# A change to a kernel

A Trainium2 kernel in raw Bass. Each change is traced through the code before it is run; then its result is given, and at the end why.

## The inputs

From the reference program:

~~~python
kernel_name = 'mk_flamingo_gated_d2_seqx_r4_66d0e7'
~~~

The reference program's inputs, by name, type and shape:

~~~text
x: float32 [16, 128, 1024]
ctx_4096: float32 [16, 128, 1024]
mask_1x1xSxS2_bk0: bool [1, 1, 128, 128]
g_xattn: float32 [2]
g_ffn: float32 [2]
L0_xattn_Wq: float32 [512, 128]
L0_xattn_Wk: float32 [512, 128]
L0_xattn_Wv: float32 [512, 128]
L0_xattn_Wo: float32 [128, 512]
L0_xattn_bo: float32 [128]
L0_xattn_g: float32 [1, 128, 1]
L0_ffn_Wb: float32 [1024, 1024]
L0_ffn_bias: float32 [1024]
L0_ffn_Wr: float32 [8, 1024]
L0_ffn_A: float32 [8, 16, 1024]
L0_ffn_Bm: float32 [8, 1024, 16]
L1_xattn_Wq: float32 [1024, 4096]
L1_xattn_Wk: float32 [1024, 1024]
L1_xattn_Wv: float32 [1024, 1024]
L1_xattn_Wo: float32 [4096, 1024]
L1_ffn_weight: float32 [1024, 1024]
L1_ffn_bias: float32 [1024]
L1_ffn_gate_w: float32 [8, 1024]
L1_ffn_in_channel_scale: float32 [8, 1024]
L1_ffn_out_channel_scale: float32 [8, 1024]
~~~

## The kernel

This version passes the check below. Parts that the changes do not touch are left out, as marked.

~~~python
from contextlib import ExitStack
import math
import numpy as np
import concourse.bass as bass
from concourse import mybir
F32 = mybir.dt.float32
F32R = mybir.dt.float32r
U8 = mybir.dt.uint8
U32 = mybir.dt.uint32
ALU = mybir.AluOpType
ACT = mybir.ActivationFunctionType
AX = mybir.AxisListType
P = 128
BANK = 512
FIRST = 1
BATCH, SEQ, DM = 16, 128, 1024
KT = DM // P
EPS = 1e-5
FLOOR = 16512
class Arena:
    def __init__(self, nc, prefix, at):
        self.nc, self.prefix, self.at, self.begins = nc, prefix, at, {}
    def __call__(self, name, shape, dt=F32, over=None):
        at = self.at if over is None else self.begins[over]
        self.begins[name] = at
        if over is None:
            self.at = at + -(-4 * math.prod(shape[1:]) // 32) * 32
        return self.nc.alloc_sbuf_tensor_at(self.prefix + name, shape, dt, offset=at)
class Stage:
# ... lines 30 to 36 stand in the diff
    VW = 4
    VC = VW * HD
# ... lines 39 to 44 stand in the diff
        sems.append(nc.alloc_semaphore(name="c_" + name))
        return sems[-1]
    cx = {"raw": [], "lo": [], "hi": []}
    for g in range(NGRP):
        cx["lo"].append(sb(f"cx{g}_lo", [P, KT, BANK], F32R))
        cx["hi"].append(sb(f"cx{g}_hi", [P, KT, BANK], F32R))
        cx["raw"].append(sb(f"cx{g}_raw", [P, KT, BANK], over=f"cx{g}_lo"))
    wk = {"lo": sb("wk_lo", [P, KT, HD], F32R), "hi": sb("wk_hi", [P, KT, HD], F32R),
          "raw": sb("wk_raw", [P, KT, HD], over="wk_lo")}
    wv = {"lo": sb("wv_lo", [P, KT, VC], F32R), "hi": sb("wv_hi", [P, KT, VC], F32R),
          "raw": sb("wv_raw", [P, KT, VC], over="wv_lo")}
    k_sb = [sb(f"k{i}", [P, 2, BANK], F32R) for i in range(2)]
    k_raw = [sb(f"k_raw{i}", [P, 2, BANK], over=f"k{i}") for i in range(2)]
    v_sb = [sb(f"v{i}", [P, 2, VC], F32R) for i in range(2)]
    rot = sb("rot", [P, BANK])
    cos, sin = sb("cos", [P, SEQ]), sb("sin", [P, SEQ])
# ... lines 61 to 66 stand in the diff
    wv_land = [sem(f"wv_land{i}") for i in range(PIECES)]
    wk_land, table_in = sem("wk_land"), sem("table_in")
    cx_hi, cx_lo_dve, cx_lo_pool = sem("cx_hi"), sem("cx_lo_dve"), sem("cx_lo_pool")
    wk_hi, wk_lo, wv_hi = sem("wk_hi"), sem("wk_lo"), sem("wv_hi")
    wv_lo_dve, wv_lo_pool = sem("wv_lo_dve"), sem("wv_lo_pool")
    made, emptied = sem("made"), sem("emptied")
    v_hi, rot_done, k_hi, k_lo = sem("v_hi"), sem("rot_done"), sem("k_hi"), sem("k_lo")
# ... lines 74 to 79 stand in the diff
        return j * (PER_J + NGRP) + PER_J + g + 1
    def v_count(j, i):
        return j * PER_J + i + 1
    def k_count(j, g):
        return j * NGRP + g + 1
    def half(j):
        return j * PER_J // BATCH
# ... lines 87 to 90 left out
    def after(engine, done, count):
        if count > 0:
            engine.wait_ge(done, count)
# ... lines 94 to 97 left out
    def low(engine, buf, view):
        return engine.tensor_tensor(view(buf["lo"]), view(buf["raw"]), view(buf["hi"]).bitcast(F32), ALU.subtract)
    sp, pool, act, dve, pe = nc.sync, nc.gpsimd, nc.scalar, nc.vector, nc.tensor
    def load_cx(b):
        sp.dma_start(tokens(b)(cx["raw"]), ctxT[b]).then_inc(cx_land[b], 16)
    def load_wv(q):
        if q > 0:
            sp.wait_ge(made, made_v(q * NKV // 2 - 1, PER_J - 1))
        src = Wv.rearrange("(k p) (q n) -> q p k n", p=P, n=VC)[q]
        for i in range(PIECES):
            sp.dma_start(piece(i)(wv["raw"]), piece(i)(src)).then_inc(wv_land[i], 16)
# ... lines 109 to 113 left out
    def store_k(j, g):
        n = k_count(j, g)
        sp.wait_ge(k_lo, n)
        sp.dma_start(k_out[g * NKV + j], k_sb[n % 2][:, :, :].bitcast(F32)).then_inc(k_store[n % 2], 16)
    def store_v(j, i):
        n, b = v_count(j, i), batch(j, i)
        first = (b // NB) * NKV + VW * half(j)
        cols = slice((b % NB) * HD, (b % NB + 1) * HD)
        sp.wait_ge(emptied, made_v(j, i))
        for m in range(2):
# ... lines 124 to 130 stand in the diff
        act.wait_ge(cx_land[b], 16)
        round_hi(cx, tokens(b)).then_inc(cx_hi, 1)
    def wv_round(q):
# ... lines 134 to 139 left out
    def v_round(j, i):
# ... lines 141 to 143 left out
        A(v_sb[n % 2][:, 0, :], bank(made_v(j, i))[:, :], ACT.Copy).then_inc(v_hi, 1)
    def k_round(j, g):
        n = k_count(j, g)
        act.wait_ge(rot_done, n)
        A(k_sb[n % 2][:, 0, :], k_raw[n % 2][:, 1, :], ACT.Copy).then_inc(k_hi, 1)
    V = nc.vector
    def cx_low_dve(b):
        dve.wait_ge(cx_hi, b + 1)
        low(V, cx, tokens(b)).then_inc(cx_lo_dve, 1)
    def wk_low(j):
        dve.wait_ge(wk_hi, j + 1)
        low(V, wk, lambda t: t[:, :, :]).then_inc(wk_lo, 1)
    def wv_low_dve(q):
        for i in range(1, PIECES, 2):
            dve.wait_ge(wv_hi, PIECES * q + i + 1)
            low(V, wv, piece(i)).then_inc(wv_lo_dve, 1)
# ... lines 160 to 164 left out
    def rotate(j, g):
        n, u = k_count(j, g), made_k(j, g)
        src, mid, r = bank(u), P // 2, rot
# ... lines 168 to 175 left out
        V.tensor_tensor(by_batch(k_raw[n % 2][:, 1, :]), by_batch(src[:, :]), w(cos, 0, P), ALU.mult)
        after(dve, rot_done, n - 1)
        V.tensor_tensor(by_batch(r[mid:P, :]), by_batch(src[0:mid, :]), w(sin, 0, mid), ALU.mult)
# ... lines 179 to 184 stand in the diff
            low(G, wv, piece(i)).then_inc(wv_lo_pool, 1)
    def cx_low(b):
        pool.wait_ge(cx_hi, b + 1)
        low(G, cx, tokens(b)).then_inc(cx_lo_pool, 1)
    def finish_k(j, g):
# ... lines 190 to 192 left out
        G.tensor_tensor(t, t, rot[:, :], ALU.add).then_inc(rot_done, 1)
# ... lines 194 to 228 left out
    def run(early):
# ... lines 230 to 232 left out
        def _(_):
# ... lines 234 to 236 left out
            G.memset(ones[:, :], 1.0).then_inc(const_pool, 1)
            G.memset(ident[:, :], 0.0).then_inc(const_pool, 1)
            pool.wait_ge(const_pool, 2)
            G.affine_select(out=ident[:, :], in_=ident[:, :], compare_op=ALU.not_equal, fill=1.0,
                            base=0, pattern=[[-1, P]], channel_multiplier=1).then_inc(const_pool, 1)
# ... lines 242 to 249 stand in the diff
                        wv_low(1)
        @block.sync
        def _(_):
# ... lines 253 to 255 left out
                load_cx(b)
            load_wk(0)
            for dst, src in ((cos, cos_t), (sin, sin_t), (m8, mask)):
# ... lines 259 to 274 stand in the diff
                sp.wait_ge(k_store[i], 16 * NKV * NGRP // 2)
                sp.wait_ge(v_store[i], 32 * NKV * PER_J // 2)
        @block.scalar
        def _(_):
            cx_round(0)
            wv_round(0)
            for b in range(1, 4):
                cx_round(b)
            wk_round(0)
# ... lines 284 to 289 stand in the diff
                    if j > 0 and i == 0:
# ... lines 291 to 296 stand in the diff
                        wv_round(1)
        @block.vector
        def _(_):
# ... lines 300 to 305 left out
            def mask_tables():
# ... lines 307 to 311 left out
                V.tensor_tensor(cos_q[:, :], cos[:, :], sees[:, :], ALU.mult).then_inc(const_dve, 1)
                V.tensor_tensor(sin_q[:, :], sin[:, :], sees[:, :], ALU.mult).then_inc(const_dve, 1)
# ... lines 314 to 335 left out
        def _(_):
            for j in range(NKV):
                if j == 1:
                    pe.wait_ge(const_dve, 1)
                    pe.wait_ge(const_pool, 3)
# ... lines 341 to 350 left out
def linear_attention_moe_stage(nc, banks, pairs, x_in, c_in, cT_in, WqT, WkT, Wv, WoT, bo, g_norm, gate_x, gate_f, WbT, bias, AT, WrT,
# ... lines 352 to 358 left out
    sb = Arena(nc, "a_", FLOOR)
    def sem(name):
        sems.append(nc.alloc_semaphore(name="a_" + name))
        return sems[-1]
# ... lines 363 to 365 left out
    raw, lo, hi = {}, {}, {}
    def split(n):
        lo[n] = sb(n + "_lo", shapes[n], F32R)
        hi[n] = sb(n + "_hi", shapes[n], F32R)
        raw[n] = sb(n + "_f", shapes[n], over=n + "_lo")
# ... lines 371 to 379 left out
    part = {n: {"hi": hi[n], "lo": lo[n]} for n in shapes}
    wq, wk, wb, cc, xn, xT = (part[n] for n in ("wq", "wk", "wb", "cc", "xn", "xT"))
# ... lines 382 to 399 left out
    gate_sb = sb("gate", [P, 1])
    tgf, tgx, gn = sb("tgf", [P, 1]), sb("tgx", [P, 1]), sb("gn", [P, 1])
    x3, x2_, x1_ = (sb(f"x{i}", [P, DM]) for i in (3, 2, 1))
# ... lines 403 to 422 left out
    LN = {n: {k: sem(f"ln_{n}_{k}") for k in ("moments", "mean", "rstd", "done")} for n in ("x", "1", "2")}
    xn_hi_done, xn_lo_done, c_hi_done, c_lo_done = (sem(n) for n in ("xn_hi", "xn_lo", "c_hi", "c_lo"))
# ... lines 425 to 439 left out
    for u, unit in enumerate(in_turn):
# ... lines 441 to 446 left out
    def after(engine, done, count):
        if count > 0:
            engine.wait_ge(done, count)
    def steps(step):
        for s in range(-1, BATCH + 3 + 1):
            step(s)
# ... lines 453 to 458 left out
    def half(i):
        return slice(i * BANK, (i + 1) * BANK)
    def quad(i):
        return slice(4 * i, 4 * i + 4)
    sp, pool, act, dve, pe = nc.sync, nc.gpsimd, nc.scalar, nc.vector, nc.tensor
    def load_x(b, early=False):
        if exists(b) and (b > 0 or early):
            after(sp, x_store[b % 4], 16 * (b // 4))
            after(sp, LN["2"]["done"], b - 3)
            sp.dma_start(x_sb[b % 4][:, :], x_in[b]).then_inc(x_land[b % 4], 16)
    def load_c(b, early=False):
# ... lines 470 to 472 left out
    def load_ct(b, early=False):
# ... lines 474 to 476 left out
    def store_x(b):
        if exists(b):
            sp.wait_ge(x2_done, b + 1)
            sp.dma_start(x_out[b], x_sb[b % 4][:, :]).then_inc(x_store[b % 4], 16)
# ... lines 481 to 494 left out
    def load_wqk():
        sp.dma_start(raw["wk"][:, :], WkT).then_inc(wqk_in, 16)
        sp.dma_start(raw["wq"][:, :], WqT).then_inc(wqk_in, 16)
    TT = nc.gpsimd.tensor_tensor
    def low(n, at=lambda t: t):
        return TT(at(lo[n]), at(raw[n]), at(hi[n]).bitcast(F32), ALU.subtract)
# ... lines 501 to 507 left out
    def rstd_x(b, early=False):
# ... lines 509 to 516 left out
    def c_lo(b, early=False):
        if exists(b) and (b > 0 or early):
            pool.wait_ge(c_hi_done, b + 1)
            low("cc", lambda t: t[:, :]).then_inc(c_lo_done, 1)
    def xn_lo(b, early=False):
        if exists(b) and (b > 0 or early):
            pool.wait_ge(xn_hi_done, b + 1)
            low("xn", lambda t: t[:, :]).then_inc(xn_lo_done, 1)
    def x_lo(b):
        if exists(b):
            pool.wait_ge(xT_hi, b + 1)
            pool.wait_ge(turned["h"], b + 1)
            low("xT", lambda t: t[:, :, :]).then_inc(xT_lo, 1)
# ... lines 530 to 549 left out
    def add_bias(b):
        if exists(b):
            pool.wait_ge(LN["1"]["done"], b + 1)
# ... lines 553 to 569 left out
    A = nc.scalar.activation
    def keep(kind, b, r, dst):
        unit = (kind, b, r)
# ... lines 573 to 636 left out
    def xn_hi(b, early=False):
# ... lines 638 to 641 left out
    def c_hi(b, early=False):
# ... lines 643 to 670 left out
    def moments_x(b, early=False):
# ... lines 672 to 674 left out
    def aggregate_x(b, early=False):
        if exists(b) and (b > 0 or early):
            aggregate("x", b)
    def normal_x(b, early=False):
# ... lines 679 to 812 left out
    def turn(kind, b, r, src):
        unit = (kind, b, r)
        if unit in bank_free:
# ... lines 816 to 922 left out
        load_x(0, early=True)
        load_vo()
        load_c(0, early=True)
        load_ct(0, early=True)
    def first_pool():
        constants()
        rstd_x(0, early=True)
    def first_low():
        wqk_low()
        xn_lo(0, early=True)
    def first_moments():
        moments_x(0, early=True)
        aggregate_x(0, early=True)
    early = {"sync": (first_loads, load_wqk),
             "act": (lambda: c_hi(0, early=True), wqk_hi_parts, lambda: xn_hi(0, early=True)),
             "dve": (first_moments, lambda: normal_x(0, early=True)),
             "pool": (first_pool, lambda: c_lo(0, early=True), first_low)}
    def run(spent, next_stage):
# ... lines 941 to 998 left out
        def _(_):
            step(-1)
            for dst, src in ((gn, g_norm), (tgx, gate_x), (gate_sb, gate_f), (bo_row, bo), (tgb, bias), (prio_sb, prio),
                             (bm, BmT)):
                sp.dma_start(dst[:, :], src).then_inc(const_in, 16)
            sp.dma_start(ar[:, :, 0:ER], AT).then_inc(const_in, 16)
            sp.dma_start(ar[:, :, ER:ER + NE], WrT).then_inc(const_in, 16)
            for k in range(KT):
                sp.dma_start(raw["wb"][:, k, :], WbT[k * P:(k + 1) * P, :]).then_inc(wb_in[k // 4], 16)
# ... lines 1008 to 1022 left out
        def _(_):
            def step(s):
                if s == 0:
                    act.wait_ge(avo_made, 1)
                    A(avo[:, :, :], blocks(p_k[:, :], H), ACT.Copy).then_inc(avo_out, 1)
                if s == 1:
                    act.wait_ge(const_in, 16 * 9)
                    A(tgx[:, :], tgx[:, :], ACT.Tanh).then_inc(gates, 1)
                    A(tgf[:, :], gate_sb[:, :], ACT.Tanh).then_inc(gates, 1)
# ... lines 1032 to 1154 left out
        def _(_):
# ... lines 1156 to 1216 left out
                n_turn(s - 2, 1)
                k_project(s + 1, 2)
            steps(step)
# ... lines 1220 to 1226 stand in the diff
    NGRP = BATCH // NB
    CAP = 30.0
    SCALE = 0.08838834764831845 / CAP
    NR = G
    NU = NB * (DM // BANK)
    HALVES = 2
    sb = Arena(nc, "g_", FLOOR)
    def sem(name):
        return nc.alloc_semaphore(name="g_" + name)
    def split(n, shape):
        lo, hi = sb(n + "_lo", shape, F32R), sb(n + "_hi", shape, F32R)
        return {"lo": lo, "hi": hi, "raw": sb(n + "_raw", shape, over=n + "_lo")}
    wq, xn = split("wq", [P, KT, G * HD]), split("xn", [P, KT, BANK])
# ... lines 1240 to 1243 left out
    rot_b, rsum = sb("rot_b", [P, BANK]), sb("rsum", [P, BANK])
    ones, ones_r = sb("ones", [P, P]), sb("ones_r", [P, P], F32R)
    wo, at = split("wo", [P, G, DM]), split("at", [P, G, BANK])
    res, tg = sb("res", [P, NB, DM]), sb("tg", [P, 1])
    k = {"hi": k_sb[:, 0, :], "lo": k_sb[:, 1, :]}
    v = {"hi": v_sb[:, 0, :], "lo": v_sb[:, 1, :]}
    wo_last = {t: wq[t][:, :, :].rearrange("p (h a) n -> p h (a n)", h=G) for t in ("raw", "hi", "lo")}
    keep, cos_q, sin_q = kept_tiles
    p_proj, p_s, p_y = banks[0:2], banks[2:4], banks[6:8]
    p_pv, p_sum = [banks[4], p_proj[1]], banks[5]
# ... lines 1254 to 1261 stand in the diff
    q_proj = sem("q_proj")
    rot_mul, rot_done, rot_hi, rot_lo = sem("rot_mul"), sem("rot_done"), sem("rot_hi"), sem("rot_lo")
    s_done, tanh_done, exp_done, masked = sem("s_done"), sem("tanh_done"), sem("exp_done"), sem("masked")
# ... lines 1265 to 1271 stand in the diff
            self.g, self.j, self.n = g, j, g * NKV + j
            self.first, self.last = first, last
            self.group_start = group_start and not first
            self.group_end = group_end and not last
            self.j_next = 0 if group_end else j + 1
            self.res_group = g - 1 if self.group_start else g
    def steps(engine, body):
        def group(g, first=False, last=False):
            body(Step(g, 0, first=first, group_start=True))
            with engine.Fori(1, NKV - 1) as j:
                body(Step(g, j))
            body(Step(g, NKV - 1, group_end=True, last=last))
        group(0, first=True)
        with engine.Fori(1, NGRP - 1) as g:
            group(g)
        group(NGRP - 1, last=True)
    def one(view, i):
        return view[bass.ds(i, 1)].rearrange("o p k n -> (o p) k n")
    def rows_of(view, i):
        return view[bass.ds(i, 1)].rearrange("o t d -> (o t) d")
    def half(name, i):
        if name == "xn":
            return lambda t: t[:, :, i * (BANK // 2):(i + 1) * (BANK // 2)]
        n = (KT if name == "wq" else G) // 2
        return lambda t: t[:, i * n:(i + 1) * n, :]
    def part(name, i, piece):
        if name == "xn":
            c = (2 * i + piece) * SEQ
            return lambda t: t[:, :, c:c + SEQ]
        n = (KT if name == "wq" else G) // 4
        m = (2 * i + piece) * n
        return lambda t: t[:, m:m + n, :]
    def bcols(b):
        return slice(b * SEQ, (b + 1) * SEQ)
    def heads(t):
        return t.rearrange("p (h t) -> p h t", h=G)
    def subtract_hi(engine, buf, view):
        return engine.tensor_tensor(view(buf["lo"]), view(buf["raw"]), view(buf["hi"]).bitcast(F32), ALU.subtract)
    sp, pool, act, dve, pe = nc.sync, nc.gpsimd, nc.scalar, nc.vector, nc.tensor
# ... lines 1311 to 1316 stand in the diff
                .then_inc(land[name][b // 2], 16)
    def load_k(n):
        sp.dma_start(k_sb[:, :, :].bitcast(F32), one(k_in, n)).then_inc(k_land, 16)
# ... lines 1320 to 1326 stand in the diff
        sp.wait_ge(y_added, FIRST + (z.n - 1) * NU + 2 * b + 2)
        sp.dma_start(rows_of(x_out, (z.g - 1) * NB + b), res[:, b, :]).then_inc(res_out[b], 16)
    def reload(z, b):
        sp.wait_ge(res_out[b], z.g * 16)
        sp.dma_start(res[:, b, :], rows_of(x_in, z.g * NB + b)).then_inc(res_in, 16)
    def body_sp(z):
        n = z.n
        if not z.last:
# ... lines 1335 to 1341 stand in the diff
            for b in range(NB - 1):
                store_res(z, b)
        if z.last:
            sp.wait_ge(s_done, FIRST + n * NB + 1)
            load_halves("wo", wo_last, one(Wo_v, z.j))
        sp.wait_ge(y_done, FIRST + n * NU)
        if not z.last:
            load_halves("wo", wo, one(Wo_v, z.j))
# ... lines 1350 to 1353 left out
        if not z.last:
            sp.wait_ge(pv_done, FIRST + n * NB + NB)
            load_v(n + 1)
        if z.group_start:
            reload(z, NB - 1)
    def xn_split(g, i):
# ... lines 1360 to 1368 stand in the diff
    def rotated(n, i):
        pool.wait_ge(rot_mul, FIRST + n * NR + i + 1)
        dst = q["raw"][:, i, :]
        nc.gpsimd.tensor_tensor(dst, dst, rot_b[:, :], ALU.add).then_inc(rot_done, 1)
# ... lines 1373 to 1385 stand in the diff
            pool.wait_ge(prob_hi, FIRST + n * NB + b + 1)
            subtract_hi(nc.gpsimd, prob[b % 2], lambda t: t[:, :]).then_inc(prob_lo, 1)
# ... lines 1388 to 1414 stand in the diff
        attn_split(3)
        if not z.last:
            for i in range(NR):
                rotated(n + 1, i)
                if i < 2:
                    wo_split(n, i, wo)
    A = nc.scalar.activation
    def round_hi(buf, view):
        return A(view(buf["hi"]), view(buf["raw"]), ACT.Copy)
    def quarters(name, buf, count, done, which):
        for m in which:
            loads = 2 if name == "xn" else 1
            act.wait_ge(land[name][m // 2], 16 * loads * count)
            round_hi(buf, part(name, m // 2, m % 2)).then_inc(done, 1)
    def rot_round(n, i):
# ... lines 1430 to 1438 stand in the diff
        n = z.n
        def softmax(b):
            e = prob[b % 2]["raw"][:, :]
            act.wait_ge(s_done, FIRST + n * NB + b + 1)
            act.wait_ge(pv_done, FIRST + n * NB + max(b - 1, 0))
            A(e, p_s[b % 2][:, :], ACT.Tanh, scale=SCALE).then_inc(tanh_done, 1)
            act.wait_ge(tanh_done, FIRST + n * NB + b + 1)
            A(e, e, ACT.Exp, scale=CAP).then_inc(exp_done, 1)
        def softmax_hi(b):
            act.wait_ge(masked, FIRST + n * NB + b + 1)
            round_hi(prob[b % 2], lambda t: t[:, :]).then_inc(prob_hi, 1)
        def attn_hi(b):
            act.wait_ge(attn_done, FIRST + n * NB + b + 1)
            round_hi(at, lambda t: t[:, :, bcols(b)]).then_inc(at_hi, 1)
        softmax(0)
# ... lines 1454 to 1460 stand in the diff
        attn_hi(0)
# ... lines 1462 to 1479 stand in the diff
        if not z.last:
            for i in range(NR):
                rot_round(n + 1, i)
                if i == 0:
                    quarters("wo", wo, n + 1, wo_hi, range(4))
    V = nc.vector
    def wo_split_dve(n, m, buf):
        dve.wait_ge(wo_hi, FIRST + n * 4 + m + 1)
        subtract_hi(V, buf, part("wo", m // 2, m % 2)).then_inc(wo_lo_dve, 1)
    def rotate(n, i):
        src = p_proj[i % 2]
        a = q["raw"][:, i, :]
        cos, sin = cos_q, sin_q
        mid = P // 2
        dve.wait_ge(q_proj, FIRST + n * NR + i + 1)
        dve.wait_ge(rot_done, FIRST + n * NR + i)
# ... lines 1496 to 1505 left out
    def first_xn_low():
        for done in (wo_lo_dve, rot_mul, y_added, masked, rsum_done, attn_done):
            dve.sem_inc(done, 1)
        for i in range(2, 4):
            dve.wait_ge(xn_hi, FIRST + i + 1)
            subtract_hi(V, xn, part("xn", i // 2, i % 2)).then_inc(xn_lo_dve, 1)
# ... lines 1512 to 1519 left out
    def body_dve(z):
# ... lines 1521 to 1525 left out
        def mask_probs(b):
            e = prob[b % 2]["raw"][:, :]
            dve.wait_ge(exp_done, FIRST + n * NB + b + 1)
            V.tensor_tensor(heads(e), heads(e), keep[:, :].rearrange("p (o t) -> p o t", o=1)
                            .to_broadcast([P, G, SEQ]), ALU.mult).then_inc(masked, 1)
# ... lines 1531 to 1536 left out
            V.tensor_tensor(at["raw"][:, :, bcols(b)], heads(p_pv[b % 2][:, :]), heads(rsum[:, :]), ALU.mult)\
# ... lines 1538 to 1557 left out
        if z.last:
            wo_split_dve(n, 3, wo_last)
        if not z.last:
            for i in range(NR):
                rotate(n + 1, i)
                if 1 <= i < 3:
                    wo_split_dve(n, i + 1, wo)
# ... lines 1565 to 1572 stand in the diff
        return mm
    def project(n):
        for h in range(G):
            if h == 1:
                pe.wait_ge(attn_done, FIRST + n * NB)
            pe.wait_ge(rot_mul, FIRST + n * NR + max(h - 1, 0))
            projection(p_proj[h % 2], wq, slice(h * HD, (h + 1) * HD), xn, n if h == 0 else None)\
                .then_inc(q_proj, 1)
    def scores(n, b):
        if b == 0:
            pe.wait_ge(rot_lo, FIRST + (n + 1) * NR)
            pe.wait_ge(k_land, 16 * n + 16)
        pe.wait_ge(tanh_done, FIRST + n * NB + max(b - 1, 0))
        for t, (p, r) in enumerate(SPLIT):
# ... lines 1587 to 1589 left out
    def values(n, b):
        pe.wait_ge(prob_lo, FIRST + n * NB + b + 1)
# ... lines 1592 to 1601 left out
    def output(n, u, w, heads_=range(G)):
        b, half_ = u // 2, u % 2
        if heads_[0] == 0:
            if half_ == 0:
                pe.wait_ge(at_lo, FIRST + n * NB + b + 1)
            pe.wait_ge(y_added, FIRST + n * NU + max(u - 1, 0))
        for h in heads_:
            if u == 0:
                if h < 2:
                    pe.wait_ge(wo_lo, FIRST + n * 2 + h + 1)
                else:
                    pe.wait_ge(wo_lo_dve, FIRST + n * 2 + h - 1)
# ... lines 1614 to 1618 left out
    def attend(n, first=False):
        def out(u, heads_=range(G)):
            if not first:
                output(n - 1, u, wo, heads_)
        out(0)
        out(1)
        scores(n, 0)
        scores(n, 1)
        out(2)
        scores(n, 2)
        values(n, 0)
        out(3)
        out(4, range(0, 2))
        scores(n, 3)
        values(n, 1)
        out(4, range(2, G))
        out(5)
        out(6, range(0, 1))
        values(n, 2)
        out(6, range(1, G))
        out(7)
        values(n, 3)
    early = {"sync": (first_wq, first_xn), "act": (first_act, first_xn_hi), "pool": (first_pool, first_low),
             "dve": (first_xn_low,)}
    def run(spent, next_stage):
        f = None
        stack = ExitStack()
        block = stack.enter_context(nc.Block())
        @block.gpsimd
        def _(_):
# ... lines 1649 to 1651 left out
            nc.gpsimd.memset(ones[:, :], 1.0).then_inc(const_pool, 1)
# ... lines 1653 to 1655 left out
            pool.wait_ge(q_proj, FIRST + NGRP * NKV * NR)
            f.early["pool"][0]()
        @block.sync
        def _(_):
            sp.dma_start(tg[:, :], gate).then_inc(const_in, 16)
            load_k(0)
            load_v(0)
            for b in range(NB):
                sp.dma_start(res[:, b, :], x_in[b]).then_inc(res_in, 16)
            steps(sp, body_sp)
            f.early["sync"][0]()
            for b in range(NB):
                sp.wait_ge(y_added, FIRST + (NGRP * NKV - 1) * NU + 2 * b + 2)
                sp.dma_start(x_out[(NGRP - 1) * NB + b], res[:, b, :]).then_inc(res_out[b], 16)
# ... lines 1670 to 1672 left out
        def _(_):
            act.wait_ge(const_in, 16)
            A(tg[:, :], tg[:, :], ACT.Tanh).then_inc(const_act, 1)
            act.wait_ge(const_pool, FIRST + 1)
            A(ones_r[:, :], ones[:, :], ACT.Copy).then_inc(const_act, 1)
# ... lines 1678 to 1682 left out
        def _(_):
            dve.wait_ge(const_act, FIRST + 1)
# ... lines 1685 to 1687 left out
            for u in range(NU):
                f.early["dve"][u]()
                add_output(NGRP * NKV - 1, u)
            f.early["dve"][NU]()
        @block.tensor
        def _(_):
            for done in (q_proj, s_done, sum_done, pv_done, y_done):
                pe.sem_inc(done, 1)
            last = NGRP * NKV - 1
            pe.wait_ge(xn_lo, FIRST + 2)
            pe.wait_ge(xn_lo_dve, 2)
            project(0)
            pe.wait_ge(const_act, FIRST + 2)
            attend(0, first=True)
            project(1)
            with pe.Fori(1, last) as n:
                attend(n)
                project(n + 1)
            attend(last)
            for u in range(NU):
                output(last, u, wo_last)
                if u == 1:
                    pe.wait_ge(attn_done, FIRST + NGRP * NKV * NB)
                f.early["pe"][u]()
        stack.close()
        return f
    return Stage(early, run)
def sign_ffn_stage(nc, banks, x_in, gate, signW, bias, gate_wT, in_scale3, out_scale3, x_out):
    NE = 8
    NS = 3 * NE
    PAIR = 2 * SEQ
    NP = BATCH // 2
    RING = 10
    def sem(name):
        return nc.alloc_semaphore(name="f_" + name)
    sb = Arena(nc, "f_", FLOOR + 32 * 1024)
    x_sb = {i: sb(f"x{i}", [P, DM]) for i in range(3)}
    xn = [sb(f"xn{i}", [P, DM]) for i in range(2)]
# ... lines 1726 to 1739 left out
    sb = Arena(nc, "f_", FLOOR + 64 * 1024)
    xnT = [sb(f"xnT{i}", [P, KT, PAIR]) for i in range(2)]
# ... lines 1742 to 1748 left out
    sb = Arena(nc, "f_", FLOOR)
# ... lines 1750 to 1752 left out
    sb = Arena(nc, "f_", FLOOR + 166 * 1024)
# ... lines 1754 to 1769 left out
    max_done, exp_done, inv_done, rt_done, rt_hi, rt_lo = (sem(n) for n in ("max_done", "exp_done", "inv_done",
# ... lines 1771 to 1775 left out
    def after(engine, done, count):
        if count > 0:
            engine.wait_ge(done, count)
    def cols(b):
        return slice((b % 2) * SEQ, (b % 2 + 1) * SEQ)
    def half(h):
        return slice(h * BANK, (h + 1) * BANK)
    sp, pool, act, dve, pe = nc.sync, nc.gpsimd, nc.scalar, nc.vector, nc.tensor
    def load_x(b):
        sp.dma_start(x_sb[b % RING][:, :], x_in[b]).then_inc(x_land[b % RING], 16)
    def first_loads():
# ... lines 1787 to 1789 left out
        sp.dma_start(tg[:, :], gate).then_inc(gate_in, 16)
# ... lines 1791 to 1795 left out
    G = nc.gpsimd
    def rstd_of(b):
# ... lines 1798 to 1800 left out
        G.tensor_tensor(rstd[i][:, :], mv[i][:, 1:2], eps[:, :], ALU.add).then_inc(eps_added, 1)
        pool.wait_ge(eps_added, b + 1)
        G.tensor_tensor(rstd[i][:, :], rstd[i][:, :], half_neg[:, :], ALU.pow).then_inc(rstd_done, 1)
    def lo(b):
# ... lines 1805 to 1809 left out
    def add_bias(b):
        pool.wait_ge(xn_done, b + 1)
        t = x_sb[b % RING][:, :]
        G.tensor_tensor(t, t, tgb[:, :], ALU.add).then_inc(xb_done, 1)
    def first_pool():
        G.memset(eps[:, :], EPS).then_inc(consts, 1)
        G.memset(half_neg[:, :], -0.5).then_inc(consts, 1)
        G.memset(ident[:, :], 0.0).then_inc(consts, 1)
        pool.wait_ge(consts, 3)
        G.affine_select(out=ident[:, :], in_=ident[:, :], compare_op=ALU.not_equal, fill=1.0,
                        base=0, pattern=[[-1, P]], channel_multiplier=1).then_inc(consts, 1)
        G.memset(of_hi[:, :], 1.0).then_inc(masks, 1)
        G.memset(of_raw[:, :], 0.0).then_inc(masks, 1)
        pool.wait_ge(masks, 2)
        G.affine_select(out=of_hi[:, :], in_=of_hi[:, :], compare_op=ALU.is_ge, fill=-1.0,
                        base=2 * NE - 1, pattern=[[-1, 1]], channel_multiplier=-1).then_inc(masks, 1)
        G.affine_select(out=of_raw[:, :], in_=of_raw[:, :], compare_op=ALU.is_ge, fill=1.0,
                        base=2 * NE - 1, pattern=[[-1, 1]], channel_multiplier=-1).then_inc(masks, 1)
# ... lines 1828 to 1832 left out
    A = nc.scalar.activation
    def turn_out(b):
        for u in range(2):
            act.wait_ge(turned, 2 * b + u + 1)
            after(act, xs_done, 4 * (b // 2 - 2) + 4)
            A(xnT[(b // 2) % 2][:, 4 * u:4 * u + 4, cols(b)],
              p_t[u][:, :].rearrange("p (k t) -> p k t", k=4), ACT.Copy).then_inc(xnT_out, 1)
    def route_exp(b):
# ... lines 1841 to 1843 left out
        A(ex[i][:, :], p_l[i][:, 0:NE], ACT.Exp, bias=small[i][:, 0:1],
          accum_out=small[i][:, 1:2]).then_inc(exp_done, 1)
    def routing_out(b):
# ... lines 1847 to 1849 left out
        A(rT[(b // 2) % 2][:, cols(b)], p_l[b % 2][0:NS, P:2 * P], ACT.Copy).then_inc(rT_out, 1)
    def scale_out(p, u):
        act.wait_ge(out_scaled, 4 * p + u + 1)
        after(act, y_done, 4 * (p - 2) + u + 1)
        A(osc[p % 2][:, u, :], p_s[u % 2][:, :], ACT.Identity, scale=tg[:, 0:1]).then_inc(osc_out, 1)
    def round_hi(b):
# ... lines 1856 to 1858 left out
        A(xs_hi[p % 2][:, :, cols(b)], xs[:, :, cols(b)], ACT.Copy).then_inc(hi_done, 1)
    def sign(k):
        act.wait_ge(w_in[k], 16)
        A(w[:, k, :], w_raw[:, k, :], ACT.Sign).then_inc(w_done, 1)
    def first_act():
        act.wait_ge(gate_in, 16)
        A(tg[:, :], tg[:, :], ACT.Tanh).then_inc(gate_done, 1)
        act.wait_ge(scale_in, 32)
        A(sc_hi[:, :, :], sc_raw[:, :, :], ACT.Copy).then_inc(scale_hi, 1)
# ... lines 1868 to 1885 left out
    def norm(b):
# ... lines 1887 to 1890 left out
        for h in range(2):
            V.bn_stats(stats[i][:, h, :], x[:, half(h)]).then_inc(moments, 1)
# ... lines 1893 to 1908 left out
    def route_share(b):
        i = b % 2
        dve.wait_ge(exp_done, b + 1)
# ... lines 1912 to 1923 left out
    def scale(p, u):
# ... lines 1925 to 1928 left out
        V.tensor_tensor(xs[:, k, :], p_s[u % 2][:, :].rearrange("p (k t) -> p k t", k=2),
                        xnT[p % 2][:, k, :], ALU.mult).then_inc(xs_done, 1)
# ... lines 1931 to 1980 left out
    def turn_routing(b):
        pe.wait_ge(rt_hi, 2 * b + 2)
        pe.wait_ge(rt_lo, b + 1)
        pe.wait_ge(exp_done, b + 1)
# ... lines 1985 to 2037 left out
    early = {"sync": (first_loads,), "pool": (first_pool,), "act": (first_act,),
             "dve": (first_norms, first_applies, nothing, first_maxima, first_shares, first_scales, first_xs, nothing,
                     nothing),
             "pe": (nothing, first_turns, first_logits, nothing, first_routing, first_in_scales, first_out_scales, nothing)}
    def run():
# ... lines 2043 to 2045 left out
        def _(_):
# ... lines 2047 to 2050 left out
            G.tensor_scalar(tgb[:, :], tgb[:, :], tg[:, 0:1], None, ALU.mult).then_inc(bias_done, 1)
# ... lines 2052 to 2064 left out
        def _(_):
# ... lines 2066 to 2069 left out
            for b in range(BATCH):
                sp.wait_ge(added, 2 * b + 2)
                sp.dma_start(x_out[b], x_sb[b % RING][:, :]).then_inc(x_store[b % RING], 16)
# ... lines 2073 to 2188 left out
def flamingo_layers(nc, a, out):
    def scratch(name, shape):
        return nc.dram_tensor(name, shape, F32, kind="Internal").ap()
    x2 = scratch("x_after_layer0", (BATCH, SEQ, DM))
# ... lines 2193 to 2212 stand in the diff
    stack.close()
def rotary_tables(seq, d):
    inv_freq = (1.0 / 10000.0 ** (np.arange(0, d, 2, dtype=np.float32) / np.float32(d))).astype(np.float32)
    phase = inv_freq[:, None] * np.arange(seq, dtype=np.float32)[None, :]
    cos, sin = np.cos(phase), np.sin(phase)
    return np.concatenate([cos, cos]), np.concatenate([sin, -sin])
def kernel(**inputs):
# ... lines 2220 to 2224 left out
    cos, sin = rotary_tables(SEQ, P)
# ... lines 2226 to 2254 left out
~~~

## The check

Each version is built for the chip and then run in the instruction-level simulator with its race detector on. The run must end, and the outputs must be finite and agree with the reference within bounds. A version can fail by a data race, a semaphore race, a deadlock, NaN or inf, wrong values, a read of memory that it has not written, or a refusal by the build. The simulator fills memory that was never written with NaN and refuses most reads of bytes that still belong to an earlier tile.

## Change 1, to the kernel above

~~~diff
--- before.py
+++ after.py
@@ -30,7 +30,7 @@
     def __init__(self, early, run, sems=()):
         self.early, self.run, self.sems = early, run, sems
 SPLIT = (("hi", "hi"), ("hi", "lo"), ("lo", "hi"))
-def key_value_stage(nc, banks, kept_tiles, ctxT, Wk, Wv, mask, cos_t, sin_t, k_out, v_out):
+def key_value_stage(nc, banks, kept_tiles, ctxT, Wk, Wv, Wq, mask, cos_t, sin_t, k_out, v_out, wq_out):
     HD, NKV = 128, 8
     NB = BANK // SEQ
     NGRP = BATCH // NB
@@ -39,6 +39,7 @@
     PER_J = BATCH * NKV // VW // NKV
     PIECES = 4
     NPS = 4
+    QP, PW = 4 * NKV, 2 * BANK
     sb = Arena(nc, "c_", FLOOR)
     sems = []
     def sem(name):
@@ -61,6 +62,10 @@
     m8 = sb("m8", [P, SEQ // 4], U32)
     mf, empty, sees = sb("mf", [P, SEQ]), sb("empty", [P, SEQ]), sb("sees", [P, SEQ])
     ident, ones = sb("ident", [P, P]), sb("ones", [P, P])
+    qp = []
+    for i in range(2):
+        qp.append({"lo": sb(f"qp{i}_lo", [P, PW], F32R), "hi": sb(f"qp{i}_hi", [P, PW], F32R),
+                   "raw": sb(f"qp{i}_raw", [P, PW], over=f"qp{i}_lo")})
     keep, cos_q, sin_q = kept_tiles
     p_u, p_m = banks[0:NPS], banks[7]
     cx_land = [sem(f"cx_land{i}") for i in range(BATCH)]
@@ -74,6 +79,12 @@
     k_store = [sem(f"k_store{i}") for i in range(2)]
     v_store = [sem(f"v_store{i}") for i in range(2)]
     const_pool, const_dve, const_pe = sem("const_pool"), sem("const_dve"), sem("const_pe")
+    qp_land, qp_store = ([sem(f"{n}{i}") for i in range(2)] for n in ("qp_land", "qp_store"))
+    qp_hi, qp_lo = sem("qp_hi"), sem("qp_lo")
+    Wq_v = Wq.rearrange("(m a p) (j n) -> j m p a n", p=P, a=2, j=NKV)
+    def qp_at(j, unit):
+        r = 6 * (j - 1) + unit
+        return [r] if 1 <= j <= 6 and unit < 6 and r < QP else []
     def made_v(j, i):
         return j * (PER_J + NGRP) + i + 1
     def made_k(j, g):
@@ -124,7 +135,25 @@
             sp.dma_start(v_out[first:first + VW].rearrange("w p s n -> p w s n")[:, :, m, cols],
                          v_sb[n % 2][:, m, :].bitcast(F32).rearrange("p (w n) -> p w n", w=VW))\
                 .then_inc(v_store[n % 2], 16)
+    def load_qp(r):
+        if r < QP:
+            after(sp, qp_store[r % 2], 32 * (r // 2))
+            sp.dma_start(qp[r % 2]["raw"].rearrange("p (a n) -> p a n", a=2), Wq_v[r // 4, r % 4])\
+                .then_inc(qp_land[r % 2], 16)
+    def store_qp(r):
+        sp.wait_ge(qp_lo, r + 1)
+        for i, part in enumerate(("hi", "lo")):
+            sp.dma_start(wq_out[r // 4, i, :, (r % 4) * PW:(r % 4 + 1) * PW], qp[r % 2][part][:, :].bitcast(F32))\
+                .then_inc(qp_store[r % 2], 16)
+    def pass_qp(j, unit):
+        for r in qp_at(j, unit):
+            store_qp(r)
+            load_qp(r + 1)
     A = nc.scalar.activation
+    def qp_round(j, unit):
+        for r in qp_at(j, unit):
+            act.wait_ge(qp_land[r % 2], 16 * (r // 2 + 1))
+            A(qp[r % 2]["hi"][:, :], qp[r % 2]["raw"][:, :], ACT.Copy).then_inc(qp_hi, 1)
     def round_hi(buf, view):
         return A(view(buf["hi"]), view(buf["raw"]), ACT.Copy)
     def cx_round(b):
@@ -179,6 +208,10 @@
         V.tensor_tensor(by_batch(r[0:mid, :]), by_batch(src[mid:P, :]), w(sin, mid, P), ALU.mult)\
             .then_inc(emptied, 1)
     G = nc.gpsimd
+    def qp_low(j, unit):
+        for r in qp_at(j, unit):
+            pool.wait_ge(qp_hi, r + 1)
+            low(G, qp[r % 2], lambda t: t[:, :]).then_inc(qp_lo, 1)
     def wv_low(q):
         for i in range(0, PIECES, 2):
             pool.wait_ge(wv_hi, PIECES * q + i + 1)
@@ -242,8 +275,12 @@
             for j in range(NKV):
                 if j == NKV - 1:
                     early["pool"][0]()
+                for i in range(3):
+                    qp_low(j, i)
                 for g in range(NGRP):
                     finish_k(j, g)
+                    if g > 0:
+                        qp_low(j, g + 2)
                     if j == NKV - 1 and 1 <= g < 3:
                         early["pool"][g]()
                     if g == 0 and j == NKV // 2 - 1:
@@ -259,16 +296,24 @@
                 sp.dma_start(dst[:, :], src).then_inc(table_in, 16)
             for b in range(4, BATCH):
                 load_cx(b)
+            load_qp(0)
             for j in range(NKV):
                 for i in range(PER_J):
                     store_v(j, i)
+                    if i > 0:
+                        pass_qp(j, i - 1)
                 if j == NKV // 2 - 1:
                     load_wv(1)
                 for g in range(NGRP):
+                    if j == NKV - 1 and g == 0:
+                        for i in range(2):
+                            sp.wait_ge(qp_store[i], 32 * QP // 2)
                     if j == NKV - 1 and g < 2:
                         sp.wait_ge(made, made_k(j, g))
                         early["sync"][g]()
                     store_k(j, g)
+                    if g > 0:
+                        pass_qp(j, g + 2)
                 if j + 1 < NKV:
                     load_wk(j + 1)
             for i in range(2):
@@ -284,6 +329,8 @@
             for j in range(NKV):
                 for i in range(PER_J):
                     v_round(j, i)
+                    if i > 0:
+                        qp_round(j, i - 1)
                     if j == 0:
                         for b in range(3 * i + 4, 3 * i + 7):
                             cx_round(b)
@@ -291,6 +338,8 @@
                         wk_round(j)
                 for g in range(NGRP):
                     k_round(j, g)
+                    if g > 0:
+                        qp_round(j, g + 2)
                     if j == NKV - 1 and g < 3:
                         early["act"][g]()
                     if g == 0 and j == NKV // 2 - 1:
@@ -1220,7 +1269,7 @@
         stack.close()
         return g
     return Stage(early, run, sems)
-def gqa_stage(nc, banks, kept_tiles, x_in, xnT, k_in, v_in, gate, Wq, Wo, x_out):
+def gqa_stage(nc, banks, kept_tiles, x_in, xnT, k_in, v_in, gate, wq_in, Wo, x_out):
     HD, NH, NKV = 128, 32, 8
     G = NH // NKV
     NB = BANK // SEQ
@@ -1254,8 +1303,8 @@
     const_in, const_pool, const_act = sem("const_in"), sem("const_pool"), sem("const_act")
     land = {n: [sem(f"{n}_land{i}") for i in range(HALVES)] for n in ("xn", "wq", "wo")}
     k_land, v_land = sem("k_land"), sem("v_land")
-    xn_hi, wq_hi, wo_hi = (sem(n + "_hi") for n in ("xn", "wq", "wo"))
-    wo_lo, wo_lo_dve, xn_lo, wq_lo = sem("wo_lo"), sem("wo_lo_dve"), sem("xn_lo"), sem("wq_lo")
+    xn_hi, wo_hi = (sem(n + "_hi") for n in ("xn", "wo"))
+    wo_lo, wo_lo_dve, xn_lo = sem("wo_lo"), sem("wo_lo_dve"), sem("xn_lo")
     xn_lo_dve = sem("xn_lo_dve")
     res_in = sem("res_in")
     res_out = [sem(f"res_out{b}") for b in range(NB)]
@@ -1265,7 +1314,6 @@
     prob_hi, prob_lo = sem("prob_hi"), sem("prob_lo")
     sum_done, pv_done, rsum_done, attn_done = (sem(n) for n in ("sum_done", "pv_done", "rsum_done", "attn_done"))
     at_hi, at_lo, y_done, y_added = sem("at_hi"), sem("at_lo"), sem("y_done"), sem("y_added")
-    Wq_v = Wq.rearrange("(k p) (j n) -> j p k n", p=P, j=NKV)
     Wo_v = Wo.rearrange("(j g p) n -> j p g n", p=P, j=NKV)
     class Step:
         def __init__(self, g, j, first=False, group_start=False, group_end=False, last=False):
@@ -1311,6 +1359,12 @@
     def load_halves(name, buf, src):
         for i in range(HALVES):
             sp.dma_start(half(name, i)(buf["raw"]), half(name, i)(src)).then_inc(land[name][i], 16)
+    def load_wq(j):
+        for i in range(HALVES):
+            for s, part in enumerate(("hi", "lo")):
+                src = wq_in[:, s].rearrange("j p (k n) -> j p k n", k=KT)
+                sp.dma_start(half("wq", i)(wq[part]).bitcast(F32), half("wq", i)(one(src, j)))\
+                    .then_inc(land["wq"][i], 16)
     def load_acts(name, buf, src, g):
         for b in range(NB):
             sp.dma_start(buf["raw"][:, :, bcols(b)], one(src, g * NB + b))\
@@ -1320,7 +1374,7 @@
     def load_v(n):
         sp.dma_start(v_sb[:, :, :].bitcast(F32), one(v_in, n)).then_inc(v_land, 16)
     def first_wq():
-        load_halves("wq", wq, one(Wq_v, 0))
+        load_wq(0)
     def first_xn():
         load_acts("xn", xn, xnT, 0)
     def store_res(z, b):
@@ -1335,7 +1389,7 @@
             sp.wait_ge(q_proj, FIRST + n * NR + NR)
             if z.group_end:
                 load_acts("xn", xn, xnT, z.g + 1)
-            load_halves("wq", wq, one(Wq_v, z.j_next))
+            load_wq(z.j_next)
             sp.wait_ge(s_done, FIRST + n * NB + NB)
             load_k(n + 1)
         if z.group_start:
@@ -1360,9 +1414,6 @@
         for m in range(2):
             pool.wait_ge(xn_hi, FIRST + g * 4 + 2 * i + m + 1)
             subtract_hi(nc.gpsimd, xn, part("xn", i, m)).then_inc(xn_lo, 1)
-    def wq_split(n, m):
-        pool.wait_ge(wq_hi, FIRST + n * 4 + m + 1)
-        subtract_hi(nc.gpsimd, wq, part("wq", m // 2, m % 2)).then_inc(wq_lo, 1)
     def wo_split(n, m, buf):
         pool.wait_ge(wo_hi, FIRST + n * 4 + m + 1)
         subtract_hi(nc.gpsimd, buf, part("wo", m // 2, m % 2)).then_inc(wo_lo, 1)
@@ -1373,13 +1424,10 @@
         pool.wait_ge(rot_hi, FIRST + n * NR + i + 1)
         subtract_hi(nc.gpsimd, q, lambda t: t[:, i, :]).then_inc(rot_lo, 1)
     def first_pool():
-        for done in (const_pool, xn_lo, wo_lo, rot_done, rot_lo, prob_lo, at_lo, wq_lo):
+        for done in (const_pool, xn_lo, wo_lo, rot_done, rot_lo, prob_lo, at_lo):
             pool.sem_inc(done, 1)
-        wq_split(0, 0)
     def first_low():
         xn_split(0, 0)
-        for m in range(1, 4):
-            wq_split(0, m)
     def body_pool(z):
         n = z.n
         def prob_split(b):
@@ -1388,27 +1436,17 @@
         def attn_split(b):
             pool.wait_ge(at_hi, FIRST + n * NB + b + 1)
             subtract_hi(nc.gpsimd, at, lambda t: t[:, :, bcols(b)]).then_inc(at_lo, 1)
-        early = not z.last and not z.group_end
         prob_split(0)
         prob_split(1)
         attn_split(0)
         prob_split(2)
-        if early:
-            wq_split(n + 1, 0)
-            wq_split(n + 1, 1)
         if z.group_end:
             xn_split(z.g + 1, 0)
         attn_split(1)
         prob_split(3)
         if z.group_end:
             xn_split(z.g + 1, 1)
-        if early:
-            wq_split(n + 1, 2)
-            wq_split(n + 1, 3)
         attn_split(2)
-        if z.group_end:
-            for m in range(4):
-                wq_split(n + 1, m)
         if z.last:
             for m in range(2):
                 wo_split(n, m, wo_last)
@@ -1430,9 +1468,8 @@
         act.wait_ge(rot_done, FIRST + n * NR + i + 1)
         round_hi(q, lambda t: t[:, i, :]).then_inc(rot_hi, 1)
     def first_act():
-        for done in (const_act, xn_hi, wq_hi, wo_hi, rot_hi, tanh_done, exp_done, prob_hi, at_hi):
+        for done in (const_act, xn_hi, wo_hi, rot_hi, tanh_done, exp_done, prob_hi, at_hi):
             act.sem_inc(done, 1)
-        quarters("wq", wq, 1, wq_hi, range(4))
     def first_xn_hi():
         quarters("xn", xn, 1, xn_hi, range(4))
     def body_act(z):
@@ -1454,7 +1491,6 @@
         softmax(1)
         softmax_hi(0)
         softmax_hi(1)
-        early = not z.last and not z.group_end
         softmax(2)
         if z.group_end:
             quarters("xn", xn, z.g + 2, xn_hi, (0, 1))
@@ -1462,18 +1498,10 @@
         softmax_hi(2)
         if z.group_end:
             quarters("xn", xn, z.g + 2, xn_hi, (2, 3))
-        if early:
-            quarters("wq", wq, n + 2, wq_hi, (0,))
         softmax(3)
-        if early:
-            quarters("wq", wq, n + 2, wq_hi, (1,))
         attn_hi(1)
         softmax_hi(3)
-        if early:
-            quarters("wq", wq, n + 2, wq_hi, (2, 3))
         attn_hi(2)
-        if z.group_end:
-            quarters("wq", wq, n + 2, wq_hi, range(4))
         if z.last:
             quarters("wo", wo_last, n + 1, wo_hi, range(4))
         attn_hi(3)
@@ -1565,8 +1593,8 @@
     M, T = nc.tensor.matmul, nc.tensor.transpose
     def projection(bank, w, cols, x, fresh=None):
         for i in range(KT):
-            if fresh is not None and i % 2 == 0:
-                pe.wait_ge(wq_lo, FIRST + 4 * fresh + i // 2 + 1)
+            if fresh is not None and i % (KT // HALVES) == 0:
+                pe.wait_ge(land["wq"][i * HALVES // KT], 32 * fresh + 32)
             for t, (a, b) in enumerate(SPLIT):
                 mm = M(bank[:, :], w[a][:, i, cols], x[b][:, i, :],
                        start=(i == 0 and t == 0), stop=(i == KT - 1 and t == 2))
@@ -2193,20 +2221,21 @@
     x3 = scratch("x_after_attention", (BATCH, SEQ, DM))
     xnT = scratch("xn_turned", (BATCH, P, KT, SEQ))
     k_split, v_split = scratch("keys_split", (32, P, 2, BANK)), scratch("values_split", (32, P, 2, BANK))
+    wq_split = scratch("query_weights_split", (8, 2, P, KT * BANK))
     stack = ExitStack()
     pairs = [stack.enter_context(nc.psum_tensor(f"pair{i}", [P, 2 * BANK], F32)) for i in range(4)]
     banks = [pair[:, i * BANK:(i + 1) * BANK] for pair in pairs for i in range(2)]
     top = Arena(nc, "t_", FLOOR + 206 * 1024)
     kept_tiles = [top(n, [P, SEQ]) for n in ("keep", "cos_q", "sin_q")]
-    kv_sems, run_kv = key_value_stage(nc, banks, kept_tiles, a["ctxT"], a["L1_Wk"], a["L1_Wv"], a["mask"], a["cos"],
-                                      a["sin"], k_split, v_split)
+    kv_sems, run_kv = key_value_stage(nc, banks, kept_tiles, a["ctxT"], a["L1_Wk"], a["L1_Wv"], a["L1_Wq"],
+                                      a["mask"], a["cos"], a["sin"], k_split, v_split, wq_split)
     first = linear_attention_moe_stage(nc, banks, pairs, a["x"], a["ctx"], a["ctxT"], a["L0_WqT"], a["L0_WkT"],
                                        a["L0_Wv"], a["L0_WoT"], a["L0_bo"], a["L0_g"], a["gate_x0"], a["gate_f0"],
                                        a["L0_WbT"], a["L0_bias"], a["L0_AT"], a["L0_WrT"], a["L0_BmT"], a["prio"], x2,
                                        xnT)
     run_kv(first.early)
     second = first.run(kv_sems, lambda: gqa_stage(nc, banks, kept_tiles, x2, xnT, k_split, v_split, a["gate_x1"],
-                                                  a["L1_Wq"], a["L1_Wo"], x3))
+                                                  wq_split, a["L1_Wo"], x3))
     third = second.run(first.sems, lambda: sign_ffn_stage(nc, banks, x3, a["gate_f1"], a["L1_signT"], a["L1_bias"],
                                                           a["L1_gateT"], a["L1_in_scale3"], a["L1_out_scale3"], out))
     third.run()
~~~

### Trace

1. The diff, hunk by hunk.
- `key_value_stage` gains `Wq` and `wq_out`, with `QP = 32` and `PW = 1024`.
- New tiles `qp0`/`qp1` have lo, hi, and raw over lo.
- New semaphores are `qp_land` x2, `qp_store` x2, `qp_hi` and `qp_lo`. New helpers are the view `Wq_v` and `qp_at`.
- SP gains `load_qp`, `store_qp` and `pass_qp`; ACT gains `qp_round`; Pool gains `qp_low`. Calls are woven into the Pool, SP and ACT loops, with a `qp_store` wait at j=7, g=0.
- `gqa_stage` takes `wq_in`. `wq_hi`, `wq_lo`, all `wq_split` calls and all wq `quarters` calls go. `load_wq` writes hi and lo directly, and PE waits on `land["wq"]`.
- The top level adds the DRAM scratch `wq_split` [8, 2, 128, 4096].

2. Space in the c arena, in bytes. cx is 4 x 2 x 16384 = 131072. wk is 8192, wv 32768, k 8192, v 8192, rot 2048 and cos/sin 1024. m8 is 128, mf/empty/sees 1536 and ident/ones 1024. That is 194176. The qp tiles add 4 x 4096 = 16384, giving 210560. The kept tiles begin at `FLOOR + 206 * 1024`, that is 210944 above `FLOOR`. It fits with 384 bytes over. The kept tiles end at 16512 + 210944 + 1536 = 228992, under 229376.

3. Semaphore count. The c stage had about 43 and now has 49; g loses two. The c and a stages are alive together, against the 256 on the core, of which some are reserved. The count in a is partly left out, so the total cannot be formed. The new ones go through `sem`, so they join the spent list.

4. Indices. `r = 6 * (j - 1) + unit`: j=1 gives 0..5, j=3 gives 12..17, j=6 gives 30 and 31, and then `r < QP` stops it. All 32 pieces are covered once. `Wq_v[r // 4, r % 4]` is [128, 2, 512], rows (2m+a)*128+p, columns j*512+n. The store puts it at column (r%4)*1024 + a*512 + n, which is k*512+n with k=2m+a. The reader's `(k n)` with `k=KT` finds exactly that. Part 0 is hi and part 1 is lo on both sides. The values match.

5. Slot reuse of qp. `load_qp(1)` waits for nothing, its slot being fresh. `load_qp(2)` waits `qp_store[0]` >= 32, which is both stores of r=0, so the raw write over lo is ordered after the reads. `load_qp(31)` waits `qp_store[1]` >= 480, the stores of 1..29 odd (15 x 32). ACT waits 16*(r//2+1): r=0 needs 16 and r=31 needs 256. Only one load per slot is in flight, so no count is filled by another. The ACT write of hi for r+2 follows the landing, which follows the stores. Pool waits `qp_hi` >= r+1, then `low` reads raw and hi and overwrites raw in place, element for element. SP waits `qp_lo` >= r+1. Each link is a completion count.

6. Can the new waits form a cycle? Take j=1. SP does store_v(1,0), store_v(1,1), then store_qp(0). That needs Pool low(0), which needs ACT round(0) after v_round(1,1). `load_qp(0)` was issued before the loop. Then load 1 is issued; ACT round(1) sits after v_round(1,2), whose buffer needs store (1,0), already issued. Unit 2 goes likewise, with its load issued after store_v(1,2).
Pool holds finish_k(1,0) until unit 2, which needs ACT v_round(1,3); that depends on PE and earlier rotations, whose finish_k Pool has already done. Unit 3 on Pool follows finish_k(1,1), which supplies `rot_done` for ACT's k_round(1,1) before its round(3). SP's store_k(1,1) precedes its store_qp(3).
At unit 5, SP issues load 6 and then load_wk(2); ACT needs wk for j=2 only after v_round(2,0). j=6 ends at unit 1. No printed link goes backwards.

7. Handover to stage a. SP waits `qp_store[i]` >= 32*32//2 = 512. Each slot gets 16 pieces x 32 = 512, so every DRAM write has landed before SP goes on to `early["sync"]` and, much later, `first_wq`. The DRAM read after write is ordered.

8. Pool's `early["pool"][0]()` at j=7 calls `constants()` before that SP wait can be seen by Pool. Might those memsets touch the qp tiles while the stores of r=30 and 31 still read them? Nothing printed orders Pool after the store of r=31. The outcome depends on where the a constants lie. Bytes from 194176 were free in c before, and cx is live at j=7, so the constants lie either in dead tables (mf, ident and so on, 191488 to 194176) or in the range now used by qp. The arena lines of stage a are left out, so this stays open. The other early work on ACT and DVE needs loads that SP issues after its wait.

9. `load_wq` in g. In the loop SP waits `q_proj` >= FIRST + n*4 + 4, which is project(n) complete. PE is the only reader of wq hi and lo, so overwriting both is safe. Each half gets hi and lo, 32 in all; PE waits `land["wq"][0]` at i=0 and `[1]` at i=4 for 32*fresh+32: n=0 needs 32, n=15 needs 512 and n=31 needs 1024. The next fill starts after project(n), so no mixing occurs. Halves are k 0..3 and 4..7, matching `i * HALVES // KT`.

10. The last step: `wo_last` reuses wq raw/hi/lo. SP waits `s_done` >= FIRST + 31*4 + 1, after project(31). ACT rounds hi only after `land["wo"]`, which that SP load feeds. No consumer of `wq_hi` or `wq_lo` remains in the printed code, and the seeding lists drop both.

11. `first_wq` now also writes wq hi, bytes 16384 to 32768 of the g arena, at SP's early point in stage a. Before, ACT wrote it after the landing. ACT had no other printed wait there than the landing, so the SP guard protected those bytes. An ACT or Pool reader of that range in stage a could now be unguarded. The call site is left out, so this too is open.

12. Legality. DMA into F32R tiles through `bitcast(F32)` moves equal dtypes, so no cast on SP. Pool takes SBUF operands only. The rounding is done by ACT before the store, and lo by Pool into F32R; the bits pass DRAM unchanged. Partition is dim 0 in all SBUF patterns. The `one(src, j)` merge is of a size-1 axis.

13. Weighing. All printed counts close. The riskiest new access is the reload of qp raw over lo, closed by `after(sp, qp_store[r % 2], 32 * (r // 2))`. What remains are two overlaps with unseen stage a tiles (steps 8 and 11), either of which would appear as a data race. The wait deliberately placed before the early loads does not reach Pool's `constants()`. The forecast is a pass, with a race as the main alternative.

Verdict before the run: it passes the check (chance of passing: 66 in 100).

### Result

The version failed with a data race.

~~~text
RaceCondition: Single-core race (core 0)
READ(g_xn_lo_3080) without proper synchronization with prior op WRITE(g_xn_lo_3080) which is Pool instruction #631, but this READ is only synchronized with Pool instructions through #630.
Prior Instruction I-14475 :  PL TensorTensor wait:S[g_xn_hi]>=8 out=[dt.float32r@g_xn_lo_3080_set+256:[[4096, 128], [512, 8], [1, 128]]] in=[dt.float32@g_xn_raw_3082_set+256:[[4096, 128], [512, 8], [1, 128]], dt.float32@g_xn_hi_3081_set+256:[[4096, 128], [512, 8], [1, 128]]] op=AluOpType.subtract  update:S[g_xn_lo]++1
Current Instruction I-17546 :  PE Matmult out=[dt.float32@pair0_set:[[1024, 128], [1, 512]]] in=[dt.float32r@g_xn_lo_3080_set:[[4096, 128], [1, 512]], dt.float32r@g_wq_hi_3078_set:[[4096, 128], [1, 128]]] start_tensor_calc=False stop_tensor_calc=False tile_size=(128, 128) tile_position=(0, 0) 
~~~

## Trying a fix

The reader is PE's `Matmult`, taking `g_wq_hi` against `g_xn_lo`; the writer is Pool #631. Its wait `g_xn_hi`>=8 is 1 + 4 + 2 + 0 + 1: g=1, i=1, m=0, the third quarter, made at step 7. `body_pool` runs `xn_split(z.g + 1, 1)` just after `prob_split(3)`, and `values(n, 3)` leaves PE ordered only through that split, #630. Only `project(0)` has a printed `xn_lo` wait. Later groups relied on `wq_lo`, whose group-end increments followed `xn_split` on Pool; the changed wait in `projection`, on `land["wq"]`, covers the DMAs alone. A repair needs a Pool completion after both splits, before `project`. `attn_split(2)` supplies one every step, at count FIRST + n*NB + 3, affine in the loop's `n`; an `xn_lo` count would need `n // NKV`.

~~~diff
--- before.py
+++ after.py
@@ -1667,4 +1667,5 @@
         out(7)
         values(n, 3)
+        pe.wait_ge(at_lo, FIRST + n * NB + 3)
     early = {"sync": (first_wq, first_xn), "act": (first_act, first_xn_hi), "pool": (first_pool, first_low),
              "dve": (first_xn_low,)}
~~~

At a group end `attn_split(2)` follows all four `xn_split` parts on Pool, so its completion covers them before the next projection. No cycle is visible: its inputs come from values already issued, and the projection's h=1 already waits for all of the step's `attn_done`. The increment of `attn_split(3)` comes later on the same engine, so the count cannot race. What remains is a fault hidden in later groups or in the handover to the last stage. Chance of passing: 88 in 100.

The patched version passed the check.

The run confirms that the wait on `at_lo` orders every later projection after both `xn_split` calls; the patched version was not run on a chip. It adds more order than needed: xn changes only at a group's end, yet PE now waits for `attn_split(2)` in every step. A wait on `xn_lo` itself would need the group: PE's loop, `with pe.Fori(1, last) as n:`, has only `n`, and could be split by group as `steps` does for SP.

## Why change 1 failed

The Trainium skill's overview, "Trainium Architecture — The Big Picture", gives the rule: engines run in parallel and synchronize only through semaphores. An operand that Pool writes and PE reads therefore needs a wait that follows the write's completion. Before the change PE's wait on `wq_lo` gave that for xn as well, because Pool made `wq_split` after both `xn_split` calls at a group's end. A chip would be exposed too: without the wait PE could read raw data, which shares those bytes, or a half-written lo.

The trace in hindsight. Step 9 was too narrow. It checked the replacement `pe.wait_ge(land["wq"][i * HALVES // KT], 32 * fresh + 32)` only for wq's own bytes. Step 10 noted that no consumer of `wq_hi` or `wq_lo` remained, but never asked what those waits had ordered.

The printed code showed it: `projection` also reads `x[b]`, and the only printed PE waits on `xn_lo` and `xn_lo_dve` stand before `project(0)`. No step followed xn across a group end. Step 13 was therefore false where it said that what remains are the two overlaps of steps 8 and 11, since the unordered read of xn lo was a third open point.

Steps 8 and 11 raised possible overlaps with tiles of the stage before. The patched version keeps those lines and passed with the race detector on, so they were not faults for the check. The byte total and the landing counts in steps 2 and 9 recount correctly.

To carry over. When a consumer's wait on another engine's semaphore is removed or replaced, list everything that engine had done or waited for before that increment, and check that each operand the consumer reads or overwrites is still ordered by some remaining wait, in every pass of the loops and at group boundaries.
